# A change to a kernel

A Trainium2 kernel in raw Bass. Each change is traced through the code before it is run; then its result is given, and at the end why.

## The inputs

From the reference program:

~~~python
kernel_name = 'mk_conv_seq_d1_conv_nchw128_f72050'
_drawn_inputs = setup_inputs
def setup_inputs(seed: int = 0):
    np.random.seed(seed)
    _w = jnp.asarray
    def _rec_inputs():
        import jax
        import jax.numpy as jnp
        _gk = jax.random.key(seed)
        x = -0.0003957 + 1 * jax.random.normal(jax.random.fold_in(_gk, 1), (32, 128, 56, 56), jnp.float32)
        return x
    x = _rec_inputs()
    def _L0_conv_setup():
        import jax, jax.numpy as jnp
        import numpy as np
        WL_W = 8
        WL_A = 8
        EPS = 1e-05
        def _quant_ste(x, bits):
            n = float(2 ** (bits - 1) - 1)
            s = jnp.max(jnp.abs(x)) + 1e-12
            xq = jnp.round(x / s * n) / n * s
            return x + jax.lax.stop_gradient(xq - x)
        def _qconv(x, w):
            xq = _quant_ste(x, WL_A)
            wq = _quant_ste(w, WL_W)
            return jax.lax.conv_general_dilated(xq, wq, window_strides=(1, 1), padding=((1, 1), (1, 1)), dimension_numbers=('NCHW', 'OIHW', 'NCHW'))
        def _bn(x, gamma, beta):
            mean = jnp.mean(x, axis=(0, 2, 3), keepdims=True)
            var = jnp.var(x, axis=(0, 2, 3), keepdims=True)
            xn = (x - mean) * jax.lax.rsqrt(var + EPS)
            return xn * gamma[None, :, None, None] + beta[None, :, None, None]
        key = jax.random.key(seed)
        ks = jax.random.split(key, 3)
        B, C, H, W = (32, 128, 56, 56)
        return {'x': jax.random.normal(ks[0], (B, C, H, W), dtype=jnp.float32), 'w1': jax.random.normal(ks[1], (C, C, 3, 3), dtype=jnp.float32) * 0.05, 'gamma1': jnp.ones((C,), dtype=jnp.float32), 'beta1': jnp.zeros((C,), dtype=jnp.float32), 'w2': jax.random.normal(ks[2], (C, C, 3, 3), dtype=jnp.float32) * 0.05, 'gamma2': jnp.ones((C,), dtype=jnp.float32), 'beta2': jnp.zeros((C,), dtype=jnp.float32)}
    _L0_conv_all = _L0_conv_setup()
    _L0_conv_in = {k: v for k, v in _L0_conv_all.items() if k in ('w1', 'gamma1', 'beta1', 'w2', 'gamma2', 'beta2', )}
    del _L0_conv_all
    return {
        "x": x,
        "L0_conv_w1": _L0_conv_in["w1"],
        "L0_conv_gamma1": _L0_conv_in["gamma1"],
        "L0_conv_beta1": _L0_conv_in["beta1"],
        "L0_conv_w2": _L0_conv_in["w2"],
        "L0_conv_gamma2": _L0_conv_in["gamma2"],
        "L0_conv_beta2": _L0_conv_in["beta2"],
    }
def setup_inputs(seed=0):
    import zlib
    import numpy as np
    out = dict(_drawn_inputs(seed))
    spreads = {'L0_conv_gamma1': (1.0, 0.2),
     'L0_conv_beta1': (0.0, 0.1),
     'L0_conv_gamma2': (1.0, 0.2),
     'L0_conv_beta2': (0.0, 0.1)}
    factors = {}
    for name, (base, spread) in spreads.items():
        noise = np.random.default_rng([zlib.crc32(name.encode()), seed]).standard_normal(out[name].shape)
        drawn = base * np.exp(spread * noise) if base else spread * noise
        out[name] = jnp.asarray(drawn.astype(out[name].dtype))
    for name, factor in factors.items():
        out[name] = (out[name] * factor).astype(out[name].dtype)
    return out
~~~

## The kernel

This version passes the check below.

~~~python
from contextlib import ExitStack
import numpy as np
import concourse.bass as bass
from concourse import mybir
ALU = mybir.AluOpType
ACT = mybir.ActivationFunctionType
AX = mybir.AxisListType
F32 = mybir.dt.float32
BF16 = mybir.dt.bfloat16
RMAX = bass.bass_isa.ReduceOp.max
P = 128
LEVELS = 127.0
MAGIC = 12582912.0
TINY = 1e-12
EPS = 1e-5
G = 8
XS = 4
ROWS = 8
def conv_bn_block(nc, x, w1, gamma1, beta1, w2, gamma2, beta2, out):
    B, C, H, W = x.shape
    assert C == P and w1.shape == (P, P, 3, 3) and B % 8 == 0 and H % ROWS == 0
    HW = H * W
    CH = H // ROWS
    CN = ROWS * W
    NG = B // G
    TAPS = 9
    HP, WP = H + 2, W + 2
    BD, AD = 6, 2
    KEPT = NG - 1
    GA, GB, GC, GD = 0, KEPT, 2 * KEPT, 3 * KEPT
    x_d = x.rearrange("b c h w -> c b (h w)")
    w1_d, w2_d = (w.rearrange("o c h w -> o (c h w)") for w in (w1, w2))
    out_d = out.rearrange("b c h w -> c b (h w)")
    y1_d = nc.dram_tensor("y1_spill", (P, B, HW), F32, kind="Internal").ap()
    y2_d = nc.dram_tensor("y2_spill", (P, B, HW), F32, kind="Internal").ap()
    with ExitStack() as ctx:
        def sb(name, shape, dt):
            return ctx.enter_context(nc.sbuf_tensor(name, shape, dt))
        def sem(name):
            return ctx.enter_context(nc.semaphore(name))
        ring = sb("ring", [P, G, HW], F32)
        x_ring = sb("x_ring", [P, XS, HW], F32)
        quant = sb("quant", [P, 2, HP, WP], BF16)
        w_raw = sb("w_raw", [P, 2, P * TAPS], F32)
        w_q = sb("w_q", [P, 2, P * TAPS], BF16)
        w_t = sb("w_t", [P, 2, TAPS, P], BF16)
        ident = sb("ident", [P, P], BF16)
        stats = sb("stats", [P, G, CH, BD], F32)
        found = sb("found", [P, G, AD + 1], F32)
        moments = sb("moments", [P, B, AD + 1], F32)
        spread = sb("spread", [P, BD], F32)
        total = sb("total", [P, AD], F32)
        x_found = sb("x_found", [P, G], F32)
        x_max = sb("x_max", [P, B], F32)
        par = sb("par", [P, 4], F32)
        magic = sb("magic", [P, 1], F32)
        w_part = sb("w_part", [P, 2], F32)
        x_part = sb("x_part", [P, 1], F32)
        z_part = sb("z_part", [P, 1], F32)
        w_range = sb("w_range", [P, 2], F32)
        x_range = sb("x_range", [P, 1], F32)
        z_range = sb("z_range", [P, 1], F32)
        w_steps = sb("w_steps", [P, 2], F32)
        x_steps = sb("x_steps", [P, 1], F32)
        sink = sb("sink", [P, 1], F32)
        names = ("ge_zero", "sign1", "gamma1_abs", "within", "var", "unit", "var_eps", "root", "r", "rr", "scale1",
                 "shift1", "scale2", "shift2", "offset", "top", "z_steps", "z_scale", "z_bias")
        numbers = sb("numbers", [P, len(names)], F32)
        def v(name):
            k = names.index(name)
            return numbers[:, k:k + 1]
        bank = [ctx.enter_context(nc.psum_tensor(f"bank{c}", [P, 512], F32)) for c in range(CH)]
        loaded = [sem(f"loaded{j}") for j in range(G)]
        x_loaded = [sem(f"x_loaded{j}") for j in range(XS)]
        stored = [sem(f"stored{j}") for j in range(G)]
        w_loaded = sem("w_loaded")
        par_loaded = sem("par_loaded")
        ident_zero = sem("ident_zero")
        ident_ready = sem("ident_ready")
        const_ready = sem("const_ready")
        range_found = sem("range_found")
        part_max = sem("part_max")
        all_max = sem("all_max")
        w_rate = sem("w_rate")
        w_scaled = sem("w_scaled")
        w_rounded = sem("w_rounded")
        w_copied = sem("w_copied")
        rate_ready = sem("rate_ready")
        scaled = sem("scaled")
        q_ready = sem("q_ready")
        chunk_ready = sem("chunk_ready")
        evicted = sem("evicted")
        sum_done = sem("sum_done")
        relu_done = sem("relu_done")
        step = sem("step")
        var_ready = sem("var_ready")
        root = sem("root")
        aggregated = sem("aggregated")
        item_counted = sem("item_counted")
        kept = sem("kept")
        max_found = sem("max_found")
        block = ctx.enter_context(nc.Block())
        def first_image(group):
            return (group % NG) * G
        def load_target(group):
            return (group + 1) * 16
        @block.sync
        def _(sp):
            def load(src, group, j):
                sp.dma_start(ring[:, j:j + 1, :],
                             src[:, bass.ds(first_image(group) + j, 1), :]).then_inc(loaded[j], 16)
            for j in range(G):
                load(x_d, 0, j)
            with sp.Fori(1, NG) as i:
                for j in range(G):
                    sp.wait_ge(range_found, (i - 1) * G + j + 1)
                    load(x_d, i, j)
            def spill_and_load(n, first_group, dst, src):
                with sp.Fori(0, KEPT) as i:
                    for j in range(G):
                        item = n * B + i * G + j
                        sp.wait_ge(evicted, CH + (item + 1) * CH)
                        sp.dma_start(dst[:, bass.ds(first_image(first_group + i) + j, 1), :],
                                     ring[:, j:j + 1, :]).then_inc(stored[j], 16)
                        sp.wait_ge(item_counted, item + 1)
                        if n == 0:
                            sp.wait_ge(max_found, item + 1)
                        sp.wait_ge(stored[j], (n * KEPT + i + 1) * 16)
                        load(src, first_group + i + 1, j)
            spill_and_load(0, GB, y1_d, x_d)
            spill_and_load(1, GC, y2_d, y1_d)
            def identity(i, j, k):
                sp.dma_start(x_ring[:, k:k + 1, :],
                             x_d[:, bass.ds(first_image(GD + i) + j, 1), :]).then_inc(x_loaded[k], 16)
            def next_identity(i, j):
                sp.wait_ge(sum_done, i * G + j + 1)
                if j < G - XS:
                    identity(i, j + XS, j)
                else:
                    identity(i + 1, j + XS - G, j - (G - XS))
            for j in range(XS):
                identity(0, j, j)
            with sp.Fori(0, NG - 1) as i:
                for j in range(G):
                    next_identity(i, j)
                    sp.wait_ge(stored[j], (2 * KEPT + i + 1) * 16)
                    load(y2_d, GD + i + 1, j)
            for j in range(G - XS):
                next_identity(NG - 1, j)
            for j in range(G):
                sp.wait_ge(stored[j], (2 * KEPT + NG) * 16)
        @block.gpsimd
        def _(pool):
            nc.gpsimd.memset(ident[:], 0.0).then_inc(ident_zero, 1)
            pool.wait_ge(ident_zero, 1)
            nc.gpsimd.affine_select(out=ident[:], in_=ident[:], compare_op=ALU.not_equal, fill=1.0, base=0,
                                    pattern=[[-1, P]], channel_multiplier=1).then_inc(ident_ready, 1)
            pool.wait_ge(part_max, 1)
            nc.gpsimd.partition_all_reduce(w_range[:], w_part[:], P, RMAX).then_inc(all_max, 1)
            pool.wait_ge(part_max, 2)
            nc.gpsimd.partition_all_reduce(x_range[:], x_part[:], P, RMAX).then_inc(all_max, 1)
            pool.wait_ge(part_max, 3)
            nc.gpsimd.partition_all_reduce(z_range[:], z_part[:], P, RMAX).then_inc(all_max, 1)
        @block.tensor
        def _(pe):
            pe.wait_ge(ident_ready, 1)
            for n in range(2):
                pe.wait_ge(w_rounded, n + 1)
                taps = w_q[:, n, :].rearrange("p (c t) -> p t c", t=TAPS)
                for t in range(TAPS):
                    turned = bank[2 * n + t // 8][:].bitcast(BF16)
                    mm = pe.transpose(turned[:, (t % 8) * P:(t % 8 + 1) * P], taps[:, t, :], ident[:])
                mm.then_inc(chunk_ready, 1)
            def convolve(n):
                with pe.Fori(0, B // 2) as i:
                    for j in range(2):
                        item = n * B + i * 2 + j
                        pe.wait_ge(q_ready, item + 1)
                        for c in range(CH):
                            pe.wait_ge(evicted, item * CH + c + 1)
                            for t in range(TAPS):
                                ky, kx = t // 3, t % 3
                                mm = pe.matmul(bank[c][:, 0:CN], w_t[:, n, t, :],
                                               quant[:, j, c * ROWS + ky:c * ROWS + ky + ROWS, kx:kx + W],
                                               start=(t == 0), stop=(t == TAPS - 1))
                            mm.then_inc(chunk_ready, 1)
            pe.wait_ge(w_copied, 2)
            convolve(0)
            convolve(1)
        @block.scalar
        def _(act):
            act.dma_start(w_raw[:, 0, :], w1_d).then_inc(w_loaded, 16)
            act.dma_start(w_raw[:, 1, :], w2_d).then_inc(w_loaded, 16)
            for k, vec in enumerate((gamma1, beta1, gamma2, beta2)):
                act.dma_start(par[:, k:k + 1], vec.rearrange("(p o) -> p o", o=1)).then_inc(par_loaded, 16)
            act.wait_ge(w_rate, 1)
            for n in range(2):
                nc.scalar.activation(w_raw[:, n, :], w_raw[:, n, :], ACT.Identity, bias=magic[:],
                                     scale=w_steps[:, n:n + 1]).then_inc(w_scaled, 1)
            for n in range(2):
                act.wait_ge(chunk_ready, n + 1)
                nc.scalar.copy(w_t[:, n, 0:8, :], bank[2 * n][:].bitcast(BF16).rearrange("p (t o) -> p t o", o=P))
                last = nc.scalar.copy(w_t[:, n, 8, :], bank[2 * n + 1][:].bitcast(BF16)[:, 0:P])
                last.then_inc(w_copied, 1)
            act.wait_ge(w_copied, 2)
            nc.scalar.copy(sink[:], magic[:]).then_inc(evicted, CH)
            def scale_item(n, group, j):
                here = ring[:, j, :]
                act.wait_ge(loaded[j], load_target(group))
                if n == 0:
                    op = nc.scalar.activation(here, here, ACT.Identity, bias=magic[:], scale=x_steps[:])
                else:
                    op = nc.scalar.activation(here, here, ACT.Relu, bias=v("z_bias"), scale=v("z_scale"))
                op.then_inc(scaled, 1)
            def turn(n, first_group, i, last):
                for j in range(G):
                    if j + 1 < G:
                        scale_item(n, first_group + i, j + 1)
                    elif not last:
                        scale_item(n, first_group + i + 1, 0)
                    item = n * B + i * G + j
                    for c in range(CH):
                        act.wait_ge(chunk_ready, 2 + item * CH + c + 1)
                        nc.scalar.copy(ring[:, j, c * CN:(c + 1) * CN], bank[c][:, 0:CN]).then_inc(evicted, 1)
            for n, first_group in ((0, GB), (1, GC)):
                act.wait_ge(rate_ready, n + 1)
                scale_item(n, first_group, 0)
                with act.Fori(0, NG - 1) as i:
                    turn(n, first_group, i, False)
                turn(n, first_group, NG - 1, True)
                act.wait_ge(var_ready, n + 1)
                nc.scalar.activation(v("root"), v("var_eps"), ACT.Sqrt).then_inc(root, 1)
            act.wait_ge(rate_ready, 3)
            with act.Fori(0, NG) as i:
                for j in range(G):
                    here = ring[:, j:j + 1, :]
                    act.wait_ge(sum_done, i * G + j + 1)
                    nc.scalar.activation(here, here, ACT.Relu, bias=v("shift2")).then_inc(relu_done, 1)
                    act.wait_ge(relu_done, i * G + j + 1)
                    act.dma_start(out_d[:, bass.ds(first_image(GD + i) + j, 1), :], here).then_inc(stored[j], 16)
        @block.vector
        def _(dve):
            links = [0]
            def link(op):
                links[0] += 1
                op.then_inc(step, 1)
                dve.wait_ge(step, links[0])
            nc.vector.memset(magic[:], MAGIC)
            link(nc.vector.memset(quant[:], 0.0))
            dve.wait_ge(w_loaded, 32)
            nc.vector.tensor_reduce(w_part[:], w_raw[:], AX.X, ALU.max,
                                    apply_absolute_value=True).then_inc(part_max, 1)
            dve.wait_ge(par_loaded, 64)
            link(nc.vector.tensor_scalar(v("ge_zero"), par[:, 0:1], 0.0, None, ALU.is_ge))
            link(nc.vector.tensor_scalar(v("sign1"), v("ge_zero"), 2.0, -1.0, ALU.mult, ALU.add))
            link(nc.vector.tensor_tensor(v("gamma1_abs"), par[:, 0:1], v("sign1"), ALU.mult))
            dve.wait_ge(all_max, 1)
            link(nc.vector.tensor_scalar(w_range[:], w_range[:], TINY, None, ALU.add))
            link(nc.vector.reciprocal(w_steps[:], w_range[:]))
            nc.vector.tensor_scalar(w_steps[:], w_steps[:], LEVELS, None, ALU.mult).then_inc(w_rate, 1)
            def x_ranges(lo, hi):
                with dve.Fori(lo, hi) as i:
                    for j in range(G):
                        dve.wait_ge(loaded[j], load_target(i))
                        nc.vector.tensor_reduce(x_found[:, j:j + 1], ring[:, j, :], AX.X, ALU.max,
                                                apply_absolute_value=True).then_inc(range_found, 1)
                    dve.wait_ge(range_found, (i + 1) * G)
                    nc.vector.tensor_copy(x_max[:, bass.ds(i * G, G)], x_found[:]).then_inc(kept, 1)
                    dve.wait_ge(kept, i + 1)
            x_ranges(0, 1)
            dve.wait_ge(w_scaled, 1)
            nc.vector.tensor_scalar(w_q[:, 0, :], w_raw[:, 0, :], MAGIC, v("sign1"),
                                    ALU.subtract, ALU.mult).then_inc(w_rounded, 1)
            dve.wait_ge(w_scaled, 2)
            nc.vector.tensor_scalar(w_q[:, 1, :], w_raw[:, 1, :], MAGIC, None,
                                    ALU.subtract).then_inc(w_rounded, 1)
            x_ranges(1, NG)
            dve.wait_ge(kept, NG)
            nc.vector.tensor_reduce(x_part[:], x_max[:], AX.X, ALU.max).then_inc(part_max, 1)
            dve.wait_ge(all_max, 2)
            link(nc.vector.tensor_scalar(x_range[:], x_range[:], TINY, None, ALU.add))
            link(nc.vector.reciprocal(x_steps[:], x_range[:]))
            nc.vector.tensor_scalar(x_steps[:], x_steps[:], LEVELS, None, ALU.mult).then_inc(rate_ready, 1)
            def round_item(n, item, j, reuse=True):
                dve.wait_ge(scaled, item + 1)
                if reuse:
                    dve.wait_ge(chunk_ready, 2 + (item - 1) * CH)
                here = ring[:, j, :].rearrange("p (h w) -> p h w", w=W)
                inside = quant[:, j % 2, 1:H + 1, 1:W + 1]
                if n == 0:
                    op = nc.vector.tensor_scalar(inside, here, MAGIC, None, ALU.subtract)
                else:
                    op = nc.vector.tensor_scalar(inside, here, MAGIC, MAGIC, ALU.add, ALU.subtract)
                op.then_inc(q_ready, 1)
            def aggregate(j):
                nc.vector.bn_aggr(found[:, j, 0:AD],
                                  stats[:, j, :, :].rearrange("p c s -> p (c s)")).then_inc(aggregated, 1)
            def keep(n, i, lo, hi):
                nc.vector.tensor_copy(moments[:, bass.ds(i * G + lo, hi - lo), :],
                                      found[:, lo:hi, :]).then_inc(kept, 1)
            def turn(n, i, last):
                for j in range(G):
                    item = n * B + i * G + j
                    if j > 0:
                        dve.wait_ge(item_counted, item)
                    if j + 1 < G or not last:
                        round_item(n, item + 1, (j + 1) % G)
                    if j > 0:
                        aggregate(j - 1)
                    for c in range(CH):
                        dve.wait_ge(evicted, CH + item * CH + c + 1)
                        op = nc.vector.bn_stats(stats[:, j, c, :], ring[:, j, c * CN:(c + 1) * CN])
                    op.then_inc(item_counted, 1)
                    if n == 0:
                        nc.vector.tensor_reduce(found[:, j, AD:AD + 1], ring[:, j, :], AX.X,
                                                ALU.max).then_inc(max_found, 1)
                dve.wait_ge(item_counted, n * B + (i + 1) * G)
                if n == 0:
                    dve.wait_ge(max_found, (i + 1) * G)
                dve.wait_ge(aggregated, n * B + (i + 1) * G - 1)
                keep(n, i, 0, G - 1)
                aggregate(G - 1)
                dve.wait_ge(aggregated, n * B + (i + 1) * G)
                keep(n, i, G - 1, G)
                dve.wait_ge(kept, NG + 2 * (n * NG + i + 1))
            def batch_norm(n, gamma, beta, x_rng):
                dve.wait_ge(kept, NG + (n + 1) * 2 * NG)
                link(nc.vector.bn_stats(spread[:], moments[:, :, 0]))
                link(nc.vector.bn_aggr(total[:], spread[:]))
                link(nc.vector.tensor_reduce(v("within"), moments[:, :, 1], AX.X, ALU.add))
                link(nc.vector.scalar_tensor_tensor(v("var"), v("within"), 1.0 / B, total[:, 1:2], ALU.mult, ALU.add))
                link(nc.vector.tensor_scalar(v("unit"), x_rng, 1.0 / LEVELS, None, ALU.mult))
                link(nc.vector.tensor_scalar(v("unit"), v("unit"), w_range[:, n:n + 1], 1.0 / LEVELS,
                                             ALU.mult, ALU.mult))
                link(nc.vector.tensor_scalar(v("var_eps"), v("var"), v("unit"), v("unit"), ALU.mult, ALU.mult))
                op = nc.vector.tensor_scalar(v("var_eps"), v("var_eps"), EPS, None, ALU.add)
                op.then_inc(var_ready, 1)
                dve.wait_ge(root, n + 1)
                link(nc.vector.reciprocal(v("r"), v("root")))
                link(nc.vector.tensor_scalar(v("rr"), v("r"), v("r"), v("var_eps"), ALU.mult, ALU.mult))
                link(nc.vector.tensor_scalar(v("rr"), v("rr"), -0.5, 1.5, ALU.mult, ALU.add))
                link(nc.vector.tensor_scalar(v("r"), v("r"), v("rr"), v("unit"), ALU.mult, ALU.mult))
                link(nc.vector.tensor_tensor(v(f"scale{n + 1}"), v("r"), gamma, ALU.mult))
                link(nc.vector.tensor_tensor(v("offset"), total[:, 0:1], v(f"scale{n + 1}"), ALU.mult))
                link(nc.vector.tensor_tensor(v(f"shift{n + 1}"), beta, v("offset"), ALU.subtract))
            for n in range(2):
                dve.wait_ge(rate_ready, n + 1)
                round_item(n, n * B, 0, reuse=(n == 1))
                with dve.Fori(0, NG - 1) as i:
                    turn(n, i, False)
                turn(n, NG - 1, True)
                if n == 0:
                    batch_norm(0, v("gamma1_abs"), par[:, 1:2], x_range[:])
                    link(nc.vector.tensor_reduce(v("top"), moments[:, :, AD], AX.X, ALU.max))
                    link(nc.vector.tensor_scalar(v("top"), v("top"), v("scale1"), v("shift1"), ALU.mult, ALU.add))
                    nc.vector.tensor_scalar(z_part[:], v("top"), 0.0, None, ALU.max).then_inc(part_max, 1)
                    dve.wait_ge(all_max, 3)
                    link(nc.vector.tensor_scalar(z_range[:], z_range[:], TINY, None, ALU.add))
                    link(nc.vector.reciprocal(v("z_steps"), z_range[:]))
                    link(nc.vector.tensor_scalar(v("z_steps"), v("z_steps"), LEVELS, None, ALU.mult))
                    link(nc.vector.tensor_tensor(v("z_scale"), v("scale1"), v("z_steps"), ALU.mult))
                    nc.vector.tensor_tensor(v("z_bias"), v("shift1"), v("z_steps"), ALU.mult).then_inc(rate_ready, 1)
            batch_norm(1, par[:, 2:3], par[:, 3:4], z_range[:])
            nc.vector.tensor_copy(sink[:], v("shift2")).then_inc(rate_ready, 1)
            with dve.Fori(0, NG) as i:
                for j in range(G):
                    here = ring[:, j, :]
                    dve.wait_ge(loaded[j], load_target(GD + i))
                    dve.wait_ge(x_loaded[j % XS], (i * (G // XS) + j // XS + 1) * 16)
                    nc.vector.scalar_tensor_tensor(here, here, v("scale2"), x_ring[:, j % XS, :],
                                                   ALU.mult, ALU.add).then_inc(sum_done, 1)
def kernel(**inputs):
    import concourse.bacc as bacc
    from concourse.bass_utils import run_bass_kernel_spmd
    names = ["x", "L0_conv_w1", "L0_conv_gamma1", "L0_conv_beta1", "L0_conv_w2", "L0_conv_gamma2", "L0_conv_beta2"]
    nc = bacc.Bacc("TRN2", target_bir_lowering=False, num_devices=1)
    arrays, args = {}, []
    for name in names:
        a = np.ascontiguousarray(inputs[name])
        arrays[f"in_{name}"] = a
        args.append(nc.dram_tensor(f"in_{name}", a.shape, mybir.dt.from_np(a.dtype), kind="ExternalInput").ap())
    shape = arrays["in_x"].shape
    args.append(nc.dram_tensor("out_0", shape, F32, kind="ExternalOutput").ap())
    conv_bn_block(nc, *args)
    result = run_bass_kernel_spmd(nc, [arrays], core_ids=[0])
    return result.results[0]["out_0"]
~~~

## The check

Each version is built for the chip and then run in the instruction-level simulator with its race detector on. The run must end, and the outputs must be finite and agree with the reference within bounds. A version can fail by a data race, a semaphore race, a deadlock, NaN or inf, wrong values, a read of memory that it has not written, or a refusal by the build. The simulator fills memory that was never written with NaN and refuses most reads of bytes that still belong to an earlier tile. The race detector takes semaphore waits and drains, with what follows from them, as order. Queue order serves between TensorE's matmuls and transposes, except in the row-tile case below; on another engine it does not order a compute instruction's write after an earlier compute instruction's read, whatever the distance. It also counts as data races, when nothing orders them, two engines on one PSUM bank and 32-partition quadrant, reads included; two matmuls from different row tiles of one tiling mode into one bank and quadrant; and two Pool instructions in which different Q7 cores both read or both write the same 16 partitions, the cores being counted from each operand's start partition. A wait on an engine's compute instruction covers its earlier compute instructions. Most reads of SBUF or PSUM bytes last written under another tensor's name are refused, padding included.

## Change 1, to the kernel above

~~~diff
--- before.py
+++ after.py
@@ -7,6 +7,7 @@
 AX = mybir.AxisListType
 F32 = mybir.dt.float32
 BF16 = mybir.dt.bfloat16
+U8 = mybir.dt.uint8
 RMAX = bass.bass_isa.ReduceOp.max
 P = 128
 LEVELS = 127.0
@@ -27,12 +28,17 @@
     HP, WP = H + 2, W + 2
     BD, AD = 6, 2
     KEPT = NG - 1
-    GA, GB, GC, GD = 0, KEPT, 2 * KEPT, 3 * KEPT
+    GA, GB, GC = 0, KEPT, 2 * KEPT
+    KEEPERS = tuple(range(0, G, G // (G // NG)))
+    AGAIN = tuple(j for j in range(G) if j not in KEEPERS)
+    NK, NA = len(KEEPERS), len(AGAIN)
+    assert NK * NG == G and NA * NG == KEPT * G and NA % 2 == 0
+    PARTS = ((0, (CH + 1) // 2), ((CH + 1) // 2, CH))
     x_d = x.rearrange("b c h w -> c b (h w)")
     w1_d, w2_d = (w.rearrange("o c h w -> o (c h w)") for w in (w1, w2))
     out_d = out.rearrange("b c h w -> c b (h w)")
     y1_d = nc.dram_tensor("y1_spill", (P, B, HW), F32, kind="Internal").ap()
-    y2_d = nc.dram_tensor("y2_spill", (P, B, HW), F32, kind="Internal").ap()
+    z8_d = nc.dram_tensor("z8_spill", (P, KEPT * G * HW), U8, kind="Internal").ap()
     with ExitStack() as ctx:
         def sb(name, shape, dt):
             return ctx.enter_context(nc.sbuf_tensor(name, shape, dt))
@@ -41,6 +47,7 @@
         ring = sb("ring", [P, G, HW], F32)
         x_ring = sb("x_ring", [P, XS, HW], F32)
         quant = sb("quant", [P, 2, HP, WP], BF16)
+        z8 = sb("z8", [P, 2, HW], U8)
         w_raw = sb("w_raw", [P, 2, P * TAPS], F32)
         w_q = sb("w_q", [P, 2, P * TAPS], BF16)
         w_t = sb("w_t", [P, 2, TAPS, P], BF16)
@@ -73,6 +80,8 @@
         loaded = [sem(f"loaded{j}") for j in range(G)]
         x_loaded = [sem(f"x_loaded{j}") for j in range(XS)]
         stored = [sem(f"stored{j}") for j in range(G)]
+        z8_stored = [sem(f"z8_stored{k}") for k in range(2)]
+        z8_loaded = [sem(f"z8_loaded{k}") for k in range(2)]
         w_loaded = sem("w_loaded")
         par_loaded = sem("par_loaded")
         ident_zero = sem("ident_zero")
@@ -90,6 +99,7 @@
         q_ready = sem("q_ready")
         chunk_ready = sem("chunk_ready")
         evicted = sem("evicted")
+        z8_ready = sem("z8_ready")
         sum_done = sem("sum_done")
         relu_done = sem("relu_done")
         step = sem("step")
@@ -100,6 +110,10 @@
         kept = sem("kept")
         max_found = sem("max_found")
         block = ctx.enter_context(nc.Block())
+        def inside(k):
+            return quant[:, k, 1:H + 1, 1:W + 1]
+        def bytes_of(k):
+            return z8[:, k, :].rearrange("p (h w) -> p h w", w=W)
         def first_image(group):
             return (group % NG) * G
         def load_target(group):
@@ -115,40 +129,54 @@
                 for j in range(G):
                     sp.wait_ge(range_found, (i - 1) * G + j + 1)
                     load(x_d, i, j)
-            def spill_and_load(n, first_group, dst, src):
-                with sp.Fori(0, KEPT) as i:
-                    for j in range(G):
-                        item = n * B + i * G + j
-                        sp.wait_ge(evicted, CH + (item + 1) * CH)
-                        sp.dma_start(dst[:, bass.ds(first_image(first_group + i) + j, 1), :],
-                                     ring[:, j:j + 1, :]).then_inc(stored[j], 16)
-                        sp.wait_ge(item_counted, item + 1)
-                        if n == 0:
-                            sp.wait_ge(max_found, item + 1)
-                        sp.wait_ge(stored[j], (n * KEPT + i + 1) * 16)
-                        load(src, first_group + i + 1, j)
-            spill_and_load(0, GB, y1_d, x_d)
-            spill_and_load(1, GC, y2_d, y1_d)
-            def identity(i, j, k):
-                sp.dma_start(x_ring[:, k:k + 1, :],
-                             x_d[:, bass.ds(first_image(GD + i) + j, 1), :]).then_inc(x_loaded[k], 16)
-            def next_identity(i, j):
-                sp.wait_ge(sum_done, i * G + j + 1)
-                if j < G - XS:
-                    identity(i, j + XS, j)
-                else:
-                    identity(i + 1, j + XS - G, j - (G - XS))
+            with sp.Fori(0, KEPT) as i:
+                for j in range(G):
+                    item = i * G + j
+                    sp.wait_ge(evicted, CH + (item + 1) * CH)
+                    sp.dma_start(y1_d[:, bass.ds(first_image(GB + i) + j, 1), :],
+                                 ring[:, j:j + 1, :]).then_inc(stored[j], 16)
+                    sp.wait_ge(item_counted, item + 1)
+                    sp.wait_ge(max_found, item + 1)
+                    sp.wait_ge(stored[j], (i + 1) * 16)
+                    load(x_d, GB + i + 1, j)
+            def identity(i, j):
+                image = (first_image(GC + KEPT) + i * NK + KEEPERS.index(j) if j in KEEPERS
+                         else (first_image(GC) + i * NA + AGAIN.index(j)) % B)
+                sp.dma_start(x_ring[:, j % XS:j % XS + 1, :],
+                             x_d[:, bass.ds(image, 1), :]).then_inc(x_loaded[j % XS], 16)
             for j in range(XS):
-                identity(0, j, j)
+                identity(0, j)
+            with sp.Fori(0, KEPT) as i:
+                for j in range(G):
+                    item = i * G + j
+                    sp.wait_ge(q_ready, B + item + 1)
+                    load(y1_d, GC + i + 1, j)
+                    at = sp.snap(item * HW)
+                    sp.wait_ge(z8_ready, item + 1)
+                    sp.dma_start(z8_d[:, bass.ds(at, HW)], z8[:, j % 2, :]).then_inc(z8_stored[j % 2], 16)
+            def z8_load(i, k, buffer_read=None):
+                at = sp.snap((i * NA + k) * HW)
+                if buffer_read is not None:
+                    sp.wait_ge(q_ready, buffer_read)
+                sp.dma_start(z8[:, k % 2, :], z8_d[:, bass.ds(at, HW)]).then_inc(z8_loaded[k % 2], 16)
+            for k in range(2):
+                sp.wait_ge(z8_stored[k], KEPT * G // 2 * 16)
+            for k in range(2):
+                z8_load(0, k)
+            def turn(i, last):
+                for j in range(G):
+                    if j in AGAIN:
+                        k = AGAIN.index(j)
+                        if k + 2 < NA or not last:
+                            z8_load(i + (k + 2) // NA, (k + 2) % NA, 2 * B + i * NA + k + 1)
+                    if j + XS < G or not last:
+                        sp.wait_ge(stored[j], (KEPT + (i + 1) * len(PARTS)) * 16)
+                        identity(i + (j + XS) // G, (j + XS) % G)
             with sp.Fori(0, NG - 1) as i:
-                for j in range(G):
-                    next_identity(i, j)
-                    sp.wait_ge(stored[j], (2 * KEPT + i + 1) * 16)
-                    load(y2_d, GD + i + 1, j)
-            for j in range(G - XS):
-                next_identity(NG - 1, j)
+                turn(i, False)
+            turn(NG - 1, True)
             for j in range(G):
-                sp.wait_ge(stored[j], (2 * KEPT + NG) * 16)
+                sp.wait_ge(stored[j], (KEPT + NG * len(PARTS)) * 16)
         @block.gpsimd
         def _(pool):
             nc.gpsimd.memset(ident[:], 0.0).then_inc(ident_zero, 1)
@@ -171,10 +199,10 @@
                     turned = bank[2 * n + t // 8][:].bitcast(BF16)
                     mm = pe.transpose(turned[:, (t % 8) * P:(t % 8 + 1) * P], taps[:, t, :], ident[:])
                 mm.then_inc(chunk_ready, 1)
-            def convolve(n):
-                with pe.Fori(0, B // 2) as i:
+            def convolve(n, first, items):
+                with pe.Fori(0, items // 2) as i:
                     for j in range(2):
-                        item = n * B + i * 2 + j
+                        item = first + i * 2 + j
                         pe.wait_ge(q_ready, item + 1)
                         for c in range(CH):
                             pe.wait_ge(evicted, item * CH + c + 1)
@@ -185,8 +213,9 @@
                                                start=(t == 0), stop=(t == TAPS - 1))
                             mm.then_inc(chunk_ready, 1)
             pe.wait_ge(w_copied, 2)
-            convolve(0)
-            convolve(1)
+            convolve(0, 0, B)
+            convolve(1, B, B)
+            convolve(1, 2 * B, NA * NG)
         @block.scalar
         def _(act):
             act.dma_start(w_raw[:, 0, :], w1_d).then_inc(w_loaded, 16)
@@ -204,6 +233,10 @@
                 last.then_inc(w_copied, 1)
             act.wait_ge(w_copied, 2)
             nc.scalar.copy(sink[:], magic[:]).then_inc(evicted, CH)
+            def restore(i, k):
+                act.wait_ge(z8_loaded[k % 2], (i * (NA // 2) + k // 2 + 1) * 16)
+                act.wait_ge(chunk_ready, 2 + (2 * B + i * NA + k - 1) * CH)
+                nc.scalar.copy(inside(k % 2), bytes_of(k % 2)).then_inc(q_ready, 1)
             def scale_item(n, group, j):
                 here = ring[:, j, :]
                 act.wait_ge(loaded[j], load_target(group))
@@ -218,26 +251,55 @@
                         scale_item(n, first_group + i, j + 1)
                     elif not last:
                         scale_item(n, first_group + i + 1, 0)
-                    item = n * B + i * G + j
-                    for c in range(CH):
-                        act.wait_ge(chunk_ready, 2 + item * CH + c + 1)
-                        nc.scalar.copy(ring[:, j, c * CN:(c + 1) * CN], bank[c][:, 0:CN]).then_inc(evicted, 1)
+                    if n == 0:
+                        item = i * G + j
+                        for c in range(CH):
+                            act.wait_ge(chunk_ready, 2 + item * CH + c + 1)
+                            nc.scalar.copy(ring[:, j, c * CN:(c + 1) * CN], bank[c][:, 0:CN]).then_inc(evicted, 1)
+                    elif not last:
+                        item = i * G + j
+                        act.wait_ge(q_ready, B + item + 1)
+                        if j >= 2:
+                            act.wait_ge(z8_stored[j % 2], (i * (G // 2) + j // 2) * 16)
+                        nc.scalar.copy(bytes_of(j % 2), inside(j % 2)).then_inc(z8_ready, 1)
+                if n == 1 and not last:
+                    for k in range(2):
+                        act.wait_ge(z8_stored[k], (i + 1) * (G // 2) * 16)
             for n, first_group in ((0, GB), (1, GC)):
                 act.wait_ge(rate_ready, n + 1)
                 scale_item(n, first_group, 0)
                 with act.Fori(0, NG - 1) as i:
                     turn(n, first_group, i, False)
                 turn(n, first_group, NG - 1, True)
+                if n == 1:
+                    restore(0, 0)
                 act.wait_ge(var_ready, n + 1)
                 nc.scalar.activation(v("root"), v("var_eps"), ACT.Sqrt).then_inc(root, 1)
+            def finish(i, j):
+                for part, (lo, hi) in enumerate(PARTS):
+                    if j in KEEPERS:
+                        act.wait_ge(sum_done, (i * NK + KEEPERS.index(j)) * len(PARTS) + part + 1)
+                    else:
+                        act.wait_ge(evicted, CH + (2 * B + i * NA + AGAIN.index(j)) * CH + hi)
+                    here = x_ring[:, j % XS:j % XS + 1, lo * CN:hi * CN]
+                    nc.scalar.activation(here, here, ACT.Relu, bias=v("shift2")).then_inc(relu_done, 1)
+                    act.wait_ge(relu_done, (i * G + j) * len(PARTS) + part + 1)
+                    act.dma_start(out_image(i, j, lo, hi), here).then_inc(stored[j], 16)
+            def out_image(i, j, lo, hi):
+                image = (first_image(GC + KEPT) + i * NK + KEEPERS.index(j) if j in KEEPERS
+                         else (first_image(GC) + i * NA + AGAIN.index(j)) % B)
+                return out_d[:, bass.ds(image, 1), lo * CN:hi * CN]
+            def last_turn(i, last):
+                for j in range(G):
+                    if j in AGAIN:
+                        k = AGAIN.index(j) + 1
+                        if k < NA or not last:
+                            restore(i + k // NA, k % NA)
+                    finish(i, j)
             act.wait_ge(rate_ready, 3)
-            with act.Fori(0, NG) as i:
-                for j in range(G):
-                    here = ring[:, j:j + 1, :]
-                    act.wait_ge(sum_done, i * G + j + 1)
-                    nc.scalar.activation(here, here, ACT.Relu, bias=v("shift2")).then_inc(relu_done, 1)
-                    act.wait_ge(relu_done, i * G + j + 1)
-                    act.dma_start(out_d[:, bass.ds(first_image(GD + i) + j, 1), :], here).then_inc(stored[j], 16)
+            with act.Fori(0, NG - 1) as i:
+                last_turn(i, False)
+            last_turn(NG - 1, True)
         @block.vector
         def _(dve):
             links = [0]
@@ -286,11 +348,10 @@
                 if reuse:
                     dve.wait_ge(chunk_ready, 2 + (item - 1) * CH)
                 here = ring[:, j, :].rearrange("p (h w) -> p h w", w=W)
-                inside = quant[:, j % 2, 1:H + 1, 1:W + 1]
                 if n == 0:
-                    op = nc.vector.tensor_scalar(inside, here, MAGIC, None, ALU.subtract)
+                    op = nc.vector.tensor_scalar(inside(j % 2), here, MAGIC, None, ALU.subtract)
                 else:
-                    op = nc.vector.tensor_scalar(inside, here, MAGIC, MAGIC, ALU.add, ALU.subtract)
+                    op = nc.vector.tensor_scalar(inside(j % 2), here, MAGIC, MAGIC, ALU.add, ALU.subtract)
                 op.then_inc(q_ready, 1)
             def aggregate(j):
                 nc.vector.bn_aggr(found[:, j, 0:AD],
@@ -299,22 +360,39 @@
                 nc.vector.tensor_copy(moments[:, bass.ds(i * G + lo, hi - lo), :],
                                       found[:, lo:hi, :]).then_inc(kept, 1)
             def turn(n, i, last):
+                def counted(items):
+                    if n == 0:
+                        dve.wait_ge(item_counted, items)
+                    else:
+                        dve.wait_ge(evicted, CH + items * CH)
                 for j in range(G):
                     item = n * B + i * G + j
                     if j > 0:
-                        dve.wait_ge(item_counted, item)
+                        counted(item)
                     if j + 1 < G or not last:
+                        if n == 1 and j > 0 and not last:
+                            dve.wait_ge(z8_ready, i * G + j)
                         round_item(n, item + 1, (j + 1) % G)
                     if j > 0:
                         aggregate(j - 1)
                     for c in range(CH):
-                        dve.wait_ge(evicted, CH + item * CH + c + 1)
-                        op = nc.vector.bn_stats(stats[:, j, c, :], ring[:, j, c * CN:(c + 1) * CN])
-                    op.then_inc(item_counted, 1)
+                        in_slot = ring[:, j, c * CN:(c + 1) * CN]
+                        if n == 0:
+                            dve.wait_ge(evicted, CH + item * CH + c + 1)
+                            op = nc.vector.bn_stats(stats[:, j, c, :], in_slot)
+                        else:
+                            dve.wait_ge(chunk_ready, 2 + item * CH + c + 1)
+                            op = nc.vector.bn_stats(stats[:, j, c, :], bank[c][:, 0:CN])
+                            if last:
+                                op = nc.vector.tensor_copy(in_slot, bank[c][:, 0:CN])
+                            op.then_inc(evicted, 1)
                     if n == 0:
+                        op.then_inc(item_counted, 1)
                         nc.vector.tensor_reduce(found[:, j, AD:AD + 1], ring[:, j, :], AX.X,
                                                 ALU.max).then_inc(max_found, 1)
-                dve.wait_ge(item_counted, n * B + (i + 1) * G)
+                if n == 1 and not last:
+                    dve.wait_ge(z8_ready, (i + 1) * G)
+                counted(n * B + (i + 1) * G)
                 if n == 0:
                     dve.wait_ge(max_found, (i + 1) * G)
                 dve.wait_ge(aggregated, n * B + (i + 1) * G - 1)
@@ -362,13 +440,27 @@
                     nc.vector.tensor_tensor(v("z_bias"), v("shift1"), v("z_steps"), ALU.mult).then_inc(rate_ready, 1)
             batch_norm(1, par[:, 2:3], par[:, 3:4], z_range[:])
             nc.vector.tensor_copy(sink[:], v("shift2")).then_inc(rate_ready, 1)
+            def add_identity(i, j):
+                x_slot = x_ring[:, j % XS, :]
+                dve.wait_ge(x_loaded[j % XS], (i * (G // XS) + j // XS + 1) * 16)
+                if j in KEEPERS:
+                    k = KEEPERS.index(j)
+                    for lo, hi in PARTS:
+                        here = x_slot[:, lo * CN:hi * CN]
+                        nc.vector.scalar_tensor_tensor(here, ring[:, i * NK + k, lo * CN:hi * CN], v("scale2"), here,
+                                                       ALU.mult, ALU.add).then_inc(sum_done, 1)
+                else:
+                    item = 2 * B + i * NA + AGAIN.index(j)
+                    for c in range(CH):
+                        here = x_slot[:, c * CN:(c + 1) * CN]
+                        dve.wait_ge(chunk_ready, 2 + item * CH + c + 1)
+                        nc.vector.scalar_tensor_tensor(here, bank[c][:, 0:CN], v("scale2"), here,
+                                                       ALU.mult, ALU.add).then_inc(evicted, 1)
+            def last_turn(i):
+                for j in range(G):
+                    add_identity(i, j)
             with dve.Fori(0, NG) as i:
-                for j in range(G):
-                    here = ring[:, j, :]
-                    dve.wait_ge(loaded[j], load_target(GD + i))
-                    dve.wait_ge(x_loaded[j % XS], (i * (G // XS) + j // XS + 1) * 16)
-                    nc.vector.scalar_tensor_tensor(here, here, v("scale2"), x_ring[:, j % XS, :],
-                                                   ALU.mult, ALU.add).then_inc(sum_done, 1)
+                last_turn(i)
 def kernel(**inputs):
     import concourse.bacc as bacc
     from concourse.bass_utils import run_bass_kernel_spmd
~~~

### Trace

1. Hunks, in order.
 - Constants: `U8`; GD is dropped; `KEEPERS`, `AGAIN`, `PARTS` are added; `y2_spill` becomes `z8_spill`.
 - Storage: `z8` in SBUF, plus `z8_stored`, `z8_loaded`, `z8_ready`; helpers `inside`, `bytes_of`.
 - sync: phase 0 spill is written out. Phase 1 reloads `ring` after `q_ready` and stores `z8`. Phase 2 loads `z8` and `x_ring`.
 - tensor: a third `convolve` over 24 items, first item 64.
 - scalar: phase 1 packs `quant` into `z8`; `restore` unpacks it and increments `q_ready`; `finish` applies Relu in `x_ring` and stores.
 - vector: phase 1 reads the banks and increments `evicted`; the last group is copied to `ring`; `add_identity` is added.

2. Constants: HW = 3136, CH = 7, CN = 448, NG = 4, KEPT = 3. `range(0, 8, 4)` gives KEEPERS (0, 4); AGAIN is (1, 2, 3, 5, 6, 7), so NK = 2, NA = 6. The assertions read 8 == 8, 24 == 24 and 6 even. GC = 6. Phase 1 groups 6, 7, 8, 9 cover images 16-23, 24-31, 0-7, 8-15. Repeated images are `(16 + i*6 + idx) % 32`, and kept ones `8 + i*2 + idx` in slots `i*NK + k`. The two maps agree with phase order and together cover all 32.

3. Space: `z8` adds 6272 bytes per partition. The large buffers (100352 + 50176 + 13456 + 9216 + 4608 + 4608) and the small ones come to about 185 KB, so the sum stays near 191 KB, well below the limit. After Relu and rounding, `quant` holds integers 0 to 127, which fit uint8.

4. Can the phase 1 reload overwrite a slot too soon? `sp.wait_ge(q_ready, B + item + 1)` follows the rounding that reads `ring[:, j]`, which itself follows `scaled`. Phase 1 no longer evicts into that slot except in the last group, which has no reload. The `y1_d` image was stored under a waited `stored[j]`. That closes it.

5. Is `z8` packed safely? Item j waits `z8_stored[j % 2]` for `(i*4 + j//2)*16`; for j = 2, i = 0 that is 16, exactly the first store. The group end waits `(i + 1)*64`. DVE overwrites `quant[(j+1) % 2]` only after `z8_ready >= i*G + j`, so the pack of the item two back has read it; at j = 0 the previous group's end wait serves. In the last group no pack occurs.

6. Who increments `evicted`? ACT reaches 7 + 224 in phase 0. DVE's first increment needs item 32's chunk, hence `q_ready` 33, whose rounding follows the phase 0 statistics that waited for every ACT eviction. These two writers are ordered. In the last group the increment sits on `tensor_copy`, and a wait on it covers the preceding `bn_stats`.

7. Who increments `q_ready`? DVE makes increments 1 to 64 through `round_item`. ACT makes 65 onward through `restore`. Is 64 ordered before 65? `restore(0, 0)` is called straight after `turn(1, GC, 3, True)`, before `act.wait_ge(var_ready, 2)`. Its waits are `z8_loaded[0] >= 16` and `chunk_ready >= 2 + (2*32 + 0 - 1)*7 = 443`.

8. The value 443 means items 0 to 62 are convolved. It covers the reads of `quant[0]` by item 62. Item 63 lies in `quant[1]`, and its rounding runs in DVE's turn at j = 6: `counted(62)`, then `round_item(1, 63, 7)` with `scaled >= 64` and `chunk_ready >= 2 + 62*7 = 436`, then increment 64.

9. Does PE's finishing item 62 require that rounding? For item 62, chunk c, PE waits `q_ready >= 63` and `evicted >= 62*7 + c + 1`. The last is 441 = 7 + 62*7, the eviction of item 61's last chunk by DVE. Those evictions precede `round_item` for 63 in DVE's program. PE can therefore finish all of item 62 and reach 443 while increment 64 is still outstanding.

10. Does another line supply the order? ACT's own last act before `restore` is `scale_item` for item 63, which precedes the DVE rounding. The `z8` load needs only the stores of the first 24 items, and `z8_load(0, k)` is called with no `buffer_read`. ACT has no wait on `q_ready` 64 or on the final evictions there. Nothing orders DVE's increment 64 against ACT's.

11. Consequence: PE's `pe.wait_ge(q_ready, 64)` for item 63 can be met by ACT's increment while `quant[1]` is still being written. Usual timing favours DVE, since item 62 is 63 matmuls long, but duration is not order. SP's wait for 65 in `z8_load(0, 2, 65)` likewise counts an unordered pair. The old kernel had only DVE on `q_ready`.

12. Later restores: `restore(0, 1)` comes after `var_ready` 2, which follows all phase 1 rounding, and waits `chunk_ready` 450, item 63 done. From there only ACT increments, so they are ordered.

13. Phase 2 liveness: at j = 1 SP loads k = 2 after `q_ready` 65. ACT reaches `restore(0, 2)` at j = 2 after item 64 is done, and DVE drains item 64 at j = 1. SP's `stored[j]` target is (3 + 2)*16 in the first trip and (3 + 8)*16 at the end; three spills and two parts per trip match. `x_loaded` targets are `i*2 + j//4 + 1`, matching one load per use. No cycle appears.

14. Hazards in `x_ring`: Relu waits `sum_done` or `evicted` up to `hi`, and the reload waits both stored parts. Kept `ring` data is ordered by the linked steps of `batch_norm`. DVE reads PSUM with one PSUM input only, which the Trainium skill permits. Whether `sp.snap` takes the plain integers of `z8_load(0, k)` is not shown, so nothing rests on it.

15. Weighing: buffers, counts and banks close. The open fault is `q_ready` passing from DVE to ACT one item early. It exists in the order graph on every run, so the detector should report PE's wait for 64 as one that unordered increments can meet. The forecast is a semaphore race.

Verdict before the run: it fails with a semaphore race (chance of passing: 17 in 100).

### Result

The version failed with a semaphore race.

~~~text
SemaphoreRace: Activation (I-1829) increments semaphore 138:q_ready from 64 to 65 and is not ordered after PE (I-3876)'s wait for it >= 64, which can be met by DVE (I-3465) (incremented it to 64) and also by this update: on hardware the wait may pass after either.
~~~

## Trying a fix

Steps 7 to 11 found this: Activation's I-1829 is the `q_ready` increment 64 to 65 in `restore(0, 0)`, PE's I-3876 the wait for 64, DVE's I-3465 the last rounding's increment. ACT must first observe DVE's 64; waiting there keeps the early restore.

~~~diff
--- before.py
+++ after.py
@@ -273,4 +273,5 @@
                 turn(n, first_group, NG - 1, True)
                 if n == 1:
+                    act.wait_ge(q_ready, 2 * B)
                     restore(0, 0)
                 act.wait_ge(var_ready, n + 1)
~~~

ACT's increment to 65 now follows all 64 increments that PE's wait counts, so it is safe even without following that wait. SP's wait for 65 then counts an ordered pair as well. No cycle appears: DVE's last rounding needs `scaled` 64 and `chunk_ready` 436, and both come before the new wait. Later restores and the handover of `evicted` recount as ordered. The remaining risk is a second fault in the large last phase that this one hid. Chance of passing: 88 in 100.

The patched version passed the check.

The run confirms that one wait, `act.wait_ge(q_ready, 2 * B)`, clears the report and that the check finds no second fault; the patched version was not run on a chip. It cures the fault, giving up only `restore(0, 0)` overlapping DVE's last rounding. "ACT must first observe DVE's 64" is too strict: by the rule below it would also serve to order ACT's increment after PE's wait for 64, for instance by a wait for `chunk_ready` 444, which PE reaches only after that wait. That variant was not run.

## Why change 1 failed

For a wait for at least a count, a further increment is safe when it is ordered after the wait, or after the increments that the wait counted. The message shows the case with neither order. Before the change `q_ready` had DVE as its only source, in program order.

On a chip too PE's wait for 64 may pass after ACT's increment, while `quant[1]` is still being written; but before item 63's first matmul PE also waits for `evicted` 442, which DVE increments after its rounding of item 63, so here PE does not convolve a half-written `quant[1]`. How often the wait would pass early was not measured.

The trace in hindsight. The forecast was right, for the reported cause. Steps 7 to 10 decided it, and they hold: 443, 436 and 441 recount correctly.

Step 11's "Usual timing favours DVE, since item 62 is 63 matmuls long" is a guess. The count 9·7 = 63 holds, but after `evicted` reaches 441 only chunk 6, nine matmuls, is sure to remain before 443. SP's wait for 65, mentioned beside it, needs both increments, so that pair cannot meet it early.

The open doubt in step 14 settles: the failing version reached the simulator, so the build accepted `sp.snap` on the integers of `z8_load(0, k)`. The patched version keeps those lines.

To carry over. When a change lets a second engine continue a semaphore's count, check each wait that the first engine's increments should meet: the second engine's first increment is safe when it is ordered after that wait, or after the increments that it counts. Here the wait for item 62 to be consumed gave neither order for PE's wait for 64.
